# Transformer block with four representations, attention and tile-routed table update

A Trainium2 kernel in raw Bass, and a series of changes to it. Each change is traced through the code, then its result is given.

`run_batches` walks 16 batches in a software pipeline, and each trip has 16 slots, one per attention group and key tile. `SLOT_STEPS` lists each slot's steps: score matmuls (`S`), row-maximum matmuls (`M`), other matmul units (`U`) in two `ps_u` banks, and the drains of those units (`E`). PE issues the matmuls, ScalarE does exponentials, copies and affine steps, VectorE does maxima, statistics, normalisation and routing, and GpSimd does gathers and layer-norm coefficients. A final part after the loop transposes one-hot tile choices, looks up table rows with matmuls, prepares token cells on VectorE, and scatters the deltas into the output with an adding DMA. In the loop, semaphores whose expected counts are computed from batch, group and row order the transfers between engines.

## The kernel

This version passes the check below. Parts that the changes do not touch are left out, as marked.

~~~python
from contextlib import ExitStack
import numpy as np
import concourse.bass as bass
from concourse import mybir
F32 = mybir.dt.float32
F32R = mybir.dt.float32r
BF16 = mybir.dt.bfloat16
I32 = mybir.dt.int32
ALU = mybir.AluOpType
ACT = mybir.ActivationFunctionType
X_AXIS = mybir.AxisListType.X
P = 128
B = 16
T = 512
C = 128
R = 4
H, DH = 16, 32
G = 4
HG = H // G
KT = T // P
SLOTS = G * KT
NT = 64
DS = 8
CL = 8
GRID = 16
LN_EPS = 1e-5
BIG = 1e30
SCORE_ROWS = 3 * DH
SHIFT_ROWS = SCORE_ROWS + 2
UNITS = [
    [("V3", 0)],
    [("OUT0", -1)],
    [("OUT1", -1)],
    [("MT1", 0), ("OUT2", -1), ("OUT3", -1)],
    [("Q3", 0)],
    [("K3", 0), ("ZT0", 1)],
    [("ZT1", 1), ("ZT2", 1), ("ZT3", 1)],
    [("MT2", 0), ("Q0", 1)],
    [("K0", 1), ("EX", 2)],
    [("Q1", 1)],
    [("SEL0T", 2), ("CONV", 2)],
    [("MT3", 0), ("K1", 1), ("EXT0", 2)],
    [("Q2", 1), ("XCT", 2)],
    [("K2", 1), ("V0", 1)],
    [("V1", 1), ("SEL1T", 2)],
    [("MT0", 1), ("V2", 1), ("EXT1", 2)],
]
ORDER = [u for slot in UNITS for u in slot]
BANK = {name: k % 2 for k, (name, _) in enumerate(ORDER)}
PARTS = {"Q": KT, "K": KT, "V": KT, "O": KT, "C": 3}
MAX_STEPS = [[(1, s) for s in range(3, 6)], [(1, s) for s in range(6, 11)], [(1, s) for s in range(11, 16)],
             [(2, s) for s in range(0, 3)]]
LN2_SLOT = [2, 4]
NORM_SLOT = [4, 6, 8, 11]
SIGN_SLOT = [5, 7, 9, 12]
ROUTE_SLOT = [6, 9, 11, 14]
PICK_SLOT = [7, 10, 13, 15]
RELOAD_SLOT = 13
IDS_SLOT = 0
GATHER_SLOT = 3
EMBED_SLOT = 6
SEL_NORM_SLOT = [10, 14]
STATS_SLOT = [15, 1]
LN1_SLOT = 2
Z_SLOT = [3, 4]
SEL_EXP_SLOT = [9, 13]
def interleave(a, b):
    keyed = [((k + 0.5) / len(x), which, step) for which, x in enumerate((a, b)) for k, step in enumerate(x)]
    return [step for _, _, step in sorted(keyed, key=lambda e: e[:2])]
def order_of_slots():
    slots = []
    for t in range(SLOTS):
        parts = [("U", name, off, p) for name, off in UNITS[t] for p in range(PARTS.get(name[0], 1))]
        rest = interleave([("M", *m) for m in MAX_STEPS[t % KT]], parts)
        few = 1 if len(rest) < 8 else 2
        steps = [("S", 0), ("S", 1)] + rest[:2] + [("S", 2)] + rest[2:2 + few] + [("S", 3)] + rest[2 + few:]
        slots.append(steps)
    ordered = []
    for steps in slots:
        outs = {}
        for k, (kind, *unit) in enumerate(steps):
            if kind == "U" and unit[2] == PARTS.get(unit[0][0], 1) - 1:
                at = min(k + 3, len(steps))
                for ahead in range(k + 1, at):
                    if steps[ahead][0] == "U" and BANK[steps[ahead][1]] == BANK[unit[0]]:
                        at = ahead
                        break
                outs.setdefault(at, []).append(("E", unit[0], unit[1]))
        ordered.append([s for k in range(len(steps) + 1) for s in outs.get(k, []) + steps[k:k + 1]])
    return ordered
SLOT_STEPS = order_of_slots()
FRONT_LOADS = 6
CONST_LOADS = 14
AHEAD = 4
FRONT_STEPS = 5
LN1_STEPS = 8
LN2_STEPS = 19
CHOOSE_STEPS = 9
ROUTE_STEPS = 17
def run_batches(eng, batch):
    for b in range(-2, 2):
        batch(b)
    with eng.Fori(2, B - 2) as b:
        batch(b)
    for b in range(B - 2, B + 1):
        batch(b)
def preparing(b, t, slot):
    return isinstance(b, int) and b == -1 and t == slot
def present(n):
    return not isinstance(n, int) or 0 <= n < B
def wait(eng, sem, value):
    if isinstance(value, int) and value <= 0:
        return
    eng.wait_ge(sem, value)
def apart(eng, carrier):
    eng.sem_inc(carrier, 1)
def build(nc, io):
    with ExitStack() as ctx:
        def sb(name, shape, dt=F32):
            return ctx.enter_context(nc.sbuf_tensor(name, shape, dt))
        def ps(name, shape):
            return ctx.enter_context(nc.psum_tensor(name, shape, F32))
        def sem(name):
            return ctx.enter_context(nc.semaphore(name))
# ... lines 125 to 194 left out
        def onehots(n):
            return xf[:, n % 2, 0:R * NT].rearrange("p (r t) -> p r t", t=NT)
        def onehot_t4(n):
            return (prob, v, attn_t, back_h)[n // 4][0:NT, n % 4, :]
        def onehot_t(n, r):
            return onehot_t4(n)[:, r * P:(r + 1) * P]
        def by_token(buf):
            return buf.rearrange("p a b -> p (a b)").rearrange("p (k j) -> p k j", j=DS)
        def grids(buf):
            return buf.rearrange("p (r j g) -> p r j g", r=R, j=DS)
# ... lines 205 to 210 left out
        def work(n):
            return grids(h_rest[:, n % 2, :])
        def mask(n):
            return grids(recip[:, :] if n % 2 else h_rest[:, 2, :])
# ... lines 215 to 304 left out
        def wait_bank(pe, b, name):
            at = [u for u, _ in ORDER].index(name)
            for back in range(1, 3 * len(ORDER)):
                k = at - back
                turn, k = k // len(ORDER), k % len(ORDER)
                before, offset = ORDER[k]
                if BANK[before] == BANK[name] and present(b + turn + offset):
                    s, per, within = freed[before]
                    wait(pe, s, (b + turn + offset) * per + within)
                    return
        def unit_bank(name):
            return ps_u[:, BANK[name], :]
        def h_tile(r):
            return h_emb[:, 2:2 + T] if r == 0 else h_rest[:, r - 1, :]
        def next_group(b, g, ahead=1):
            return (b, g + ahead) if g + ahead < G else (b + 1, g + ahead - G)
        def group_before(b, g):
            return (b, g - 1) if g > 0 else (b - 1, G - 1)
# ... lines 323 to 354 left out
            def prepare():
                sp.wait_ge(setup_vec, 5)
                sp.dma_start(recip[0:1, :].rearrange("o (t j) -> o t j", j=DS), tile_sign[:, :]).then_inc(sign_row, 16)
            def spill(n, r):
                sp.dma_start(out_rows[n, r], h_tile(r)).then_inc(spilled, 16)
# ... lines 360 to 374 left out
            def shift_rows(n, g):
                sp.wait_ge(shift_t_ready, n * G + g + 1)
                for part in range(2):
                    row = SCORE_ROWS + part
                    sp.dma_start(q_stack[row:row + 1, g, :, :].bitcast(F32).rearrange("o i (q c) -> o (i q) c", c=P),
                                 shift_t[part * 16:part * 16 + 16, :].bitcast(F32)).then_inc(shift_in, 16)
# ... lines 381 to 424 left out
        def _(pe):
            mm = nc.tensor.matmul
            def transposes(out, ins, n_cols=P):
                for j, a in enumerate(ins):
                    last = nc.tensor.transpose(out[:, j * n_cols:(j + 1) * n_cols], a, ident[:, :])
                return last
            def product3(out, lhs, rhs, c):
                for a, w in ((0, 0), (1, 0), (0, 1)):
                    last = mm(out, lhs(a), rhs(w), start=(c == 0 and a == w), stop=(c == KT - 1 and w == 1))
                return last
            def unit(b, name, n, part):
                bank = unit_bank(name)
                j = int(name[-1]) if name[-1].isdigit() else 0
                if part == 0:
                    if name == "EX":
                        pe.wait_ge(emb_ready, n + 1)
                    elif name in ("SEL0T", "SEL1T"):
                        pe.wait_ge(sel_ready, 2 * n + int(name[3]) + 1)
                    elif name == "CONV":
                        pe.wait_ge(h_emb_ready, n + 1)
                    elif name[:3] == "EXT":
                        pe.wait_ge(sel_t_ready, 2 * n + j + 1)
                    elif name == "XCT":
                        pe.wait_ge(conv_ready, n + 1)
                    elif name[:2] == "ZT":
                        pe.wait_ge(z_ready, R * n + R)
                    elif name[0] in "QKV":
                        pe.wait_ge(z_lo, KT * n + KT)
                    elif name[:3] == "OUT":
                        pe.wait_ge(attn_ready, G * n + G)
                    elif name[:2] == "MT":
                        pe.wait_ge(shift_ready, 2 * (G * n + j) + 2)
                    wait_bank(pe, b, name)
                if name == "EX":
                    transposes(bank, [emb[:, t, :] for t in range(KT)]).then_inc(front_mm, 1)
                elif name in ("SEL0T", "SEL1T"):
                    transposes(bank, [sel[:, t, :] for t in range(KT)]).then_inc(front_mm, 1)
                elif name == "CONV":
                    last = mm(bank, conv_w[:, part, :], h_emb[:, part:part + T], start=(part == 0), stop=(part == 2))
                    if part == 2:
                        last.then_inc(front_mm, 1)
                elif name[:3] == "EXT":
                    mm(bank, spos[:, j, :], sel_t[:, :], start=True, stop=True).then_inc(front_mm, 1)
                elif name == "XCT":
                    transposes(bank, [h_rest[:, 1, t * P:(t + 1) * P] for t in range(KT)]).then_inc(front_mm, 1)
                elif name[:2] == "ZT":
                    transposes(bank, [h_tile(r)[:, j * P:(j + 1) * P] for r in range(R)]).then_inc(z_mm, 1)
                elif name[0] in "QK":
                    w, done = (wq, q_mm) if name[0] == "Q" else (wk, k_mm)
                    last = product3(bank, lambda a: w[a][:, part, j * P:(j + 1) * P], lambda a: z_t[a][:, part, :], part)
                    if part == KT - 1:
                        last.then_inc(done, 1)
                elif name[0] == "V":
                    last = product3(bank, lambda a: z_t[a][:, part, j * P:(j + 1) * P], lambda a: wv[a][:, part, :], part)
                    if part == KT - 1:
                        last.then_inc(v_mm, 1)
                elif name[:3] == "OUT":
                    last = mm(bank, attn_t[:, part, j * P:(j + 1) * P], wo[:, part, :], start=(part == 0), stop=(part == KT - 1))
                    if part == KT - 1:
                        last.then_inc(out_mm, 1)
                elif name[:2] == "MT":
                    nc.tensor.transpose(bank[0:2 * HG * KT, 0:P], shift[:, :].bitcast(F32), ident[:, :]).then_inc(shift_mm, 1)
            def batch(b):
                for t in range(SLOTS):
# ... lines 489 to 491 left out
                    for step in SLOT_STEPS[t]:
                        mn, mg = next_group(b, g, step[1]) if step[0] == "M" else (B, 0)
                        if present(mn):
                            s = step[2]
                            i, qt = divmod(s, KT)
                            if s == 0:
                                pe.wait_ge(q_stack_in, 80 * (G * mn + mg + 1))
                                pe.wait_ge(k_stack_in, 80 * (G * mn + mg + 1))
                            wait(pe, max_ready, 64 * mn + 16 * mg + s - 1)
                            mm(ps_m[:, s % 2, :], q_stack[0:SCORE_ROWS, mg, i, qt * P:(qt + 1) * P],
                               k_stack[0:SCORE_ROWS, mg, i, :], start=True, stop=True).then_inc(max_mm, 1)
                        elif step[0] == "S" and present(b):
                            i = step[1]
                            if kt == 0 and i == 0:
                                pe.wait_ge(shift_in, 32 * (G * b + g + 1))
                            wait(pe, prob_ready, 64 * b + 4 * t + i - 1)
                            mm(ps_t[:, i % 2, :], k_stack[0:SHIFT_ROWS, g, i, kt * P:(kt + 1) * P],
                               q_stack[0:SHIFT_ROWS, g, i, :], start=True, stop=True).then_inc(score_mm, 1)
                        elif step[0] == "U" and present(b + step[2]):
                            unit(b, step[1], b + step[2], step[3])
                    if present(b):
                        if g == 0:
                            pe.wait_ge(v_ready, KT * b + kt + 1)
                        if kt == 0:
                            wait(pe, raw_ready, G * b + g)
                        for i in range(HG):
                            hh = HG * g + i
# ... lines 519 to 525 left out
            def prepare():
                pe.wait_ge(sign_row, 16)
                pe.wait_ge(setup_vec, 2)
                mm(unit_bank("EX"), ones[0:1, :], recip[0:1, :], start=True, stop=True).then_inc(sign_bcast, 1)
                pe.wait_ge(setup_vec, 6)
                pe.wait_ge(weight_in, 16 * 4)
# ... lines 532 to 546 left out
                    pe.wait_ge(fin_act, n - 1)
                for r in range(R):
                    last = nc.tensor.transpose(ps_u[0:NT, n % 2, r * P:(r + 1) * P], onehots(n)[:, r, :], ident[:, :])
                last.then_inc(fin_pe, 1)
            pe.wait_ge(fin_vec, 1 + B)
            def rows_of(n):
                pe.wait_ge(fin_act, n + 1)
                for r in range(R):
                    k = 3 * (n * R + r)
                    bank = (ps_s, ps_v)[n // AHEAD % 2]
                    last = mm(bank[:, k:k + 3], onehot_t(n, r), table[:, 256:259], start=True, stop=True)
                return last
            for n in range(AHEAD):
                last = rows_of(n)
            last.then_inc(fin_tok, 1)
            for n in range(B):
                pair = (ps_t, ps_m)[n % 2]
                if n >= 2:
                    pe.wait_ge(fin_free, n - 1)
                for r in range(R):
                    last = mm(pair[:, r // 2, (r % 2) * 256:(r % 2) * 256 + 256], onehot_t(n, r), table[:, 0:256],
                              start=True, stop=True)
                last.then_inc(fin_tab, 1)
                if n + AHEAD < B:
                    last = rows_of(n + AHEAD)
                    if n % AHEAD == AHEAD - 1:
                        last.then_inc(fin_tok, 1)
        @block.scalar
        def _(act):
            a = nc.scalar.activation
            def prepare():
                act.wait_ge(weight_in, 16 * 4)
                for src, dst in ((prob, wq), (v, wk), (attn_t, wv)):
                    a(dst[0][:, :, :], src[:, :, :], ACT.Copy).then_inc(weight_hi, 1)
                act.wait_ge(const_in, 16 * CONST_LOADS)
            def z_tiles(n, half):
                act.wait_ge(ln1_pool, LN1_STEPS * (n + 1))
                act.wait_ge(spilled, 64 * (n + 1))
                for r in range(2 * half, 2 * half + 2):
                    a(h_tile(r), h_tile(r), ACT.Identity, bias=shift1[:, r:r + 1],
                      scale=rstd1[:, r:r + 1]).then_inc(z_ready, 1)
            def sel_exps(n, which, src):
                act.wait_ge(sel_max, 2 * n + which + 1)
                wait(act, front_mm, 7 * n + (2 if which else -1))
                for t in range(KT):
                    last = a(sel[:, t, :], src[:, t, :], ACT.Exp, bias=sel_stat[:, 1, t:t + 1],
                             accum_out=sel_stat[:, 2, t:t + 1])
                last.then_inc(sel_exp, 1)
            def unit(b, name, n):
                bank = unit_bank(name)
                j = int(name[-1]) if name[-1].isdigit() else 0
                if name == "EX":
                    act.wait_ge(front_mm, 7 * n + 1)
                    wait(act, z_mm, KT * n)
                    a(h_emb[:, 2:2 + T].rearrange("c (p t) -> c t p", t=KT),
                      bank.rearrange("c (t p) -> c t p", t=KT), ACT.Copy).then_inc(h_emb_ready, 1)
                elif name in ("SEL0T", "SEL1T"):
                    j = int(name[3])
                    act.wait_ge(front_mm, 7 * n + (6 if j else 2))
                    wait(act, front_mm, 7 * n + (4 if j else 0))
                    a(sel_t[:, :], bank, ACT.Copy).then_inc(sel_t_ready, 1)
                elif name[:3] == "EXT":
                    act.wait_ge(front_mm, 7 * n + (7 if j else 4))
                    wait(act, z_mm, KT * n)
                    out = h_rest[:, 2 * j, :]
                    if j == 0:
                        out, bank = out.rearrange("c (p t) -> c t p", t=KT), bank.rearrange("c (t p) -> c t p", t=KT)
                    a(out, bank, ACT.Copy).then_inc(ext_ready, 1)
                elif name == "CONV":
                    act.wait_ge(front_mm, 7 * n + 3)
                    wait(act, z_mm, KT * n)
                    a(h_rest[:, 1, :], bank, ACT.Identity, bias=conv_b[:, 0:1]).then_inc(conv_ready, 1)
                elif name[:2] == "ZT":
                    act.wait_ge(z_mm, KT * n + j + 1)
                    wait(act, k_mm, G * n)
                    wait(act, v_mm, KT * n)
                    a(z_t[0][:, j, :], bank, ACT.Copy).then_inc(z_hi, 1)
                elif name[0] in "QK":
                    which = "QK".index(name[0])
                    act.wait_ge((q_mm, k_mm)[which], G * n + j + 1)
                    wait(act, (q_stack_in, k_stack_in)[which], 80 * (G * n + j))
                    a(qk_part[0][:, which, :], bank, ACT.Identity, bias=bqk[:, which, j:j + 1]).then_inc(qk_hi_ready, 1)
                elif name[0] == "V":
                    act.wait_ge(v_mm, KT * n + j + 1)
                    wait(act, attn_mm, 16 * (n - 1) + 12 + j + 1)
                    a(v[:, j, :], bank, ACT.Copy).then_inc(v_ready, 1)
                elif name[:2] == "MT":
                    act.wait_ge(shift_mm, G * n + j + 1)
                    wait(act, shift_in, 32 * (G * n + j))
                    a(shift_t[:, :], bank[0:2 * HG * KT, 0:P], ACT.Copy).then_inc(shift_t_ready, 1)
            def raw(n, g):
                if not present(n):
                    return
                act.wait_ge(attn_mm, 16 * n + 4 * g + 4)
                wait(act, attn_ready, G * n + g)
                a(recip[:, :], ps_s[:, :], ACT.Copy)
                wait(act, out_mm, R * n)
                a(attn_t[:, g, :], ps_v[:, :], ACT.Copy).then_inc(raw_ready, 1)
            def stages(b, t):
                if t in Z_SLOT and present(b + 1):
                    z_tiles(b + 1, Z_SLOT.index(t))
                if t == SEL_EXP_SLOT[0] and present(b + 2):
                    sel_exps(b + 2, 0, emb)
                if t == SEL_EXP_SLOT[1] and present(b + 2):
                    act.wait_ge(front_mm, 7 * (b + 2) + 5)
                    sel_exps(b + 2, 1, unit_bank("XCT").rearrange("p (t c) -> p t c", t=KT))
                n = b - 1
                if present(n) and t in NORM_SLOT:
                    r = NORM_SLOT.index(t)
                    act.wait_ge(ln2_pool, LN2_STEPS * (2 * n + r // 2 + 1))
                    wait(act, route_vec, ROUTE_STEPS * (R * n + r - 2) + CHOOSE_STEPS + 1)
                    a(xf[:, r % 2, :], back_h[:, r, :], ACT.Identity, bias=coef[:, r, 3:4],
                      scale=coef[:, r, 2:3]).then_inc(xn_ready, 1)
                    act.wait_ge(xn_ready, R * n + r + 1)
                    a(back_h[:, r, :], back_h[:, r, :], ACT.Identity, bias=coef[:, r, 1:2],
                      scale=coef[:, r, 0:1]).then_inc(base_ready, 1)
                if present(n) and t in SIGN_SLOT:
                    r = SIGN_SLOT.index(t)
                    act.wait_ge(xf_ready, R * n + r + 1)
                    wait(act, route_vec, ROUTE_STEPS * (R * n + r - 2) + 1)
                    a(sign[:, r % 2, :], xf[:, r % 2, :], ACT.Sign).then_inc(sign_ready, 1)
            def batch(b):
                for t in range(SLOTS):
                    if preparing(b, t, 0):
                        prepare()
                    for step in SLOT_STEPS[t]:
                        if step[0] == "S" and present(b):
                            i = step[1]
                            act.wait_ge(score_mm, 64 * b + 4 * t + i + 1)
                            if i == 0:
                                wait(act, attn_mm, 16 * b + t)
                            a(prob[:, i, :], ps_t[:, i % 2, :], ACT.Exp, scale=float(DH) ** -0.5).then_inc(prob_ready, 1)
                        if step == ("S", 3):
# ... lines 680 to 691 left out
        def _(dve):
# ... lines 693 to 699 left out
            def prepare():
                dve.wait_ge(const_in, 16 * CONST_LOADS)
                vec.reduce_sum(mean_slope[:, :], table[:, 128:256].rearrange("t (j g) -> t j g", g=GRID), X_AXIS).then_inc(setup_vec, 1)
                dve.wait_ge(setup_vec, 3)
                vec.tensor_scalar(tile_sign[:, :], mean_slope[:, :], 0.0, None, ALU.is_lt).then_inc(setup_vec, 1)
                dve.wait_ge(setup_vec, 4)
                vec.scalar_tensor_tensor(tile_sign[:, :], mean_slope[:, :], 0.0, tile_sign[:, :],
# ... lines 707 to 712 left out
                dve.wait_ge(bias_mm, 1)
                vec.tensor_tensor(bout[:, :], unit_bank("EX"), bout[:, :], ALU.add).then_inc(setup_vec, 1)
                for k, (src, dst) in enumerate(((prob, wq), (v, wk), (attn_t, wv))):
                    dve.wait_ge(weight_hi, k + 1)
                    vec.tensor_tensor(dst[1][:, :, :], src[:, :, :], dst[0][:, :, :].bitcast(F32), ALU.subtract).then_inc(weight_lo, 1)
                dve.wait_ge(weight_lo, 3)
            def embed(n):
                dve.wait_ge(rows_in, 64 * (n + 1))
                vec.scalar_tensor_tensor(emb[:, :, :], emb[:, :, :], float(np.sqrt(np.float32(C))), posenc[:, :, :],
                                         ALU.mult, ALU.add).then_inc(emb_ready, 1)
            def chain(n, k, ins):
                ins.then_inc(front_vec, 1)
                dve.wait_ge(front_vec, FRONT_STEPS * n + k)
            def selection_max(n, which, src):
                chain(n, 2 * which + 1, vec.reduce_max(sel_stat[:, 0, :], src, X_AXIS))
                ins = vec.tensor_scalar(sel_stat[:, 1, :], sel_stat[:, 0, :], -1.0, None, ALU.mult)
                ins.then_inc(sel_max, 1)
            def selection_norm(n, which):
                dve.wait_ge(sel_exp, 2 * n + which + 1)
                chain(n, 2 * which + 2, vec.reciprocal(sel_stat[:, 3, :], sel_stat[:, 2, :]))
                vec.tensor_tensor(sel[:, :, :], sel[:, :, :], sel_stat[:, 3, :].unsqueeze(2).to_broadcast([P, KT, C]),
                                  ALU.mult).then_inc(sel_ready, 1)
            def unit(b, name, n):
                bank = unit_bank(name)
                j = int(name[-1]) if name[-1].isdigit() else 0
                if name == "EX":
                    dve.wait_ge(emb_ready, n + 1)
                    selection_max(n, 0, emb[:, :, :])
                elif name == "XCT":
                    dve.wait_ge(front_mm, 7 * n + 5)
                    selection_max(n, 1, bank.rearrange("p (t c) -> p t c", t=KT))
                elif name[:2] == "ZT":
                    dve.wait_ge(z_hi, KT * n + j + 1)
                    vec.tensor_tensor(z_t[1][:, j, :], bank, z_t[0][:, j, :].bitcast(F32), ALU.subtract).then_inc(z_lo, 1)
                elif name[0] in "QK":
                    which = "QK".index(name[0])
                    dve.wait_ge(qk_hi_ready, 8 * n + 2 * j + which + 1)
                    vec.scalar_tensor_tensor(qk_part[1][:, which, :], bank, bqk[:, which, j:j + 1],
                                             qk_part[0][:, which, :].bitcast(F32), ALU.add, ALU.subtract).then_inc(qk_lo_ready, 1)
                elif name[:3] == "OUT":
                    dve.wait_ge(out_mm, R * n + j + 1)
                    dve.wait_ge(bout_added, R * n + R)
                    vec.tensor_tensor(back_h[:, j, :], bank, back_h[:, j, :], ALU.add).then_inc(h2_ready, 1)
                    dve.wait_ge(h2_ready, R * n + j + 1)
                    vec.bn_stats(stats2[:, j, :], back_h[:, j, :]).then_inc(ln2_stats, 1)
                    dve.wait_ge(ln2_stats, 2 * (R * n + j) + 1)
                    wait(dve, ln2_pool, LN2_STEPS * (2 * (n - 1) + j // 2 + 1))
                    apart(dve, dve_carrier)
                    vec.bn_aggr(mv2[:, j, :], stats2[:, j, :]).then_inc(ln2_stats, 1)
            def ln1_first(n):
                dve.wait_ge(h_emb_ready, n + 1)
                dve.wait_ge(conv_ready, n + 1)
                dve.wait_ge(ext_ready, 2 * n + 1)
                for r in range(R - 1):
                    vec.bn_stats(stats1[:, r, :], h_tile(r))
            def ln1_last(n):
                dve.wait_ge(ext_ready, 2 * n + 2)
                chain(n, 5, vec.bn_stats(stats1[:, R - 1, :], h_tile(R - 1)))
                wait(dve, ln1_pool, LN1_STEPS * n)
                apart(dve, dve_carrier)
                for r in range(R):
                    last = vec.bn_aggr(mv1[:, r, :], stats1[:, r, :])
                last.then_inc(ln1_stats, 1)
            def route(n, r):
                first = ROUTE_STEPS * (R * n + r)
                done = [0]
                def step(ins):
                    done[0] += 1
                    ins.then_inc(route_vec, 1)
                    return first + done[0]
# ... lines 783 to 794 left out
                yield step(vec.reduce_max(key_max[:, :], key[:, :], X_AXIS))
                wait(dve, masked, R * n + r - 1)
                yield step(vec.tensor_scalar(onehot[:, r % 2, :], key[:, :], key_max[:, 0:1], None, ALU.is_equal))
                yield step(vec.tensor_tensor(picked[:, :], onehot[:, r % 2, :], iota_tile[:, :], ALU.mult))
# ... lines 799 to 804 left out
                def step(ins):
                    done[0] += 1
                    ins.then_inc(route_vec, 1)
                    return first + done[0]
# ... lines 809 to 822 left out
            def routing(b, t):
                for slot, stage in ((PICK_SLOT, pick), (ROUTE_SLOT, route)):
                    if t in slot and present(b - 1):
                        for count in stage(b - 1, slot.index(t)):
                            yield
                            dve.wait_ge(route_vec, count)
            def batch(b):
                for t in range(SLOTS):
# ... lines 831 to 835 left out
                        selection_norm(b + 2, SEL_NORM_SLOT.index(t))
                    if kt == KT - 1 and present(mn):
                        dve.wait_ge(max_ready, 16 * group + 16)
                        wait(dve, shift_mm, group)
                        vec.tensor_scalar(shift[:, 0:16], row_max[:, mg % 2, :], -1.0, None, ALU.mult).then_inc(shift_ready, 1)
                        dve.wait_ge(shift_ready, 2 * group + 1)
                        vec.scalar_tensor_tensor(shift[:, 16:32], row_max[:, mg % 2, :], -1.0, shift[:, 0:16].bitcast(F32),
                                                 ALU.mult, ALU.subtract).then_inc(shift_ready, 1)
                    between = routing(b, t)
                    if kt == 0:
                        normed = 0
                    norm_goal = 0 if not present(an) else HG if kt > 0 or ag == G - 1 else HG // 2
                    for step in SLOT_STEPS[t]:
                        if step[0] == "M":
                            mn, mg = next_group(b, g, step[1])
                            if present(mn):
                                k = step[2]
                                dve.wait_ge(max_mm, 64 * mn + 16 * mg + k + 1)
                                if k == 0:
                                    wait(dve, shift_ready, 2 * (G * mn + mg - 1))
                                vec.reduce_max(row_max[:, mg % 2, k:k + 1], ps_m[:, k % 2, :], X_AXIS).then_inc(max_ready, 1)
                        if step[0] == "M" or step == ("S", 3):
                            if normed < norm_goal:
                                if normed == 0:
                                    dve.wait_ge(raw_ready, G * an + ag + 1)
                                cols = slice(normed * P, (normed + 1) * P)
                                vec.reciprocal(recip[:, cols], recip[:, cols]).then_inc(recip_ready, 1)
                                normed += 1
                                if normed == HG:
                                    dve.wait_ge(recip_ready, 16 * an + 4 * ag + 4)
                                    vec.tensor_tensor(attn_t[:, ag, :], attn_t[:, ag, :], recip[:, :], ALU.mult).then_inc(attn_ready, 1)
                            else:
                                next(between, None)
                        elif step[0] == "E" and present(b + step[2]):
                            unit(b, step[1], b + step[2])
                        elif step[0] == "S" or step[0] == "U":
                            next(between, None)
                    assert normed >= norm_goal
                    for _ in between:
                        pass
                    if t == STATS_SLOT[0] and present(b + 2):
                        ln1_first(b + 2)
                    if t == STATS_SLOT[1] and present(b + 1):
                        ln1_last(b + 1)
                    if preparing(b, t, STATS_SLOT[1]):
                        prepare()
                    if t == EMBED_SLOT and present(b + 2):
# ... lines 883 to 886 left out
            def step(ins):
                ins.then_inc(fin_vec, 1)
                chain_end[0] += 1
                dve.wait_ge(fin_vec, chain_end[0])
# ... lines 891 to 893 left out
                vec.tensor_tensor(onehots(n), iota_tile[:, :].unsqueeze(1).to_broadcast([P, R, NT]),
                                  tile_idx[:, n, :].unsqueeze(2).to_broadcast([P, R, NT]), ALU.is_equal).then_inc(fin_vec, 1)
                chain_end[0] += 1
            dve.wait_ge(fin_pe, 1)
            vec.reduce_max(table[:, 258:259], ps_m[0:NT, 0, 0:P], X_AXIS)
            step(vec.tensor_reduce(table[:, 257:258], ps_m[0:NT, 1, 0:P], X_AXIS, ALU.min))
            step(vec.tensor_tensor(place[:, :, :], row_base[:, :, :], tile_idx[:, :, :], ALU.add))
            def prepare_tokens(n0, n1):
                rows = slice(n0 * R, n1 * R)
                step(vec.tensor_copy(tok[:, :, rows], (ps_s, ps_v)[n0 // AHEAD % 2][:, 3 * n0 * R:3 * n1 * R].rearrange("p (k c) -> p c k", c=3)))
                low, high = (tok[:, c, rows] for c in (1, 2))
                inv = span[:, rows]
                step(vec.tensor_tensor(inv, high, low, ALU.subtract))
                step(vec.tensor_scalar(inv, inv, 1e-8, None, ALU.add))
                step(vec.reciprocal(inv, inv))
                u = by_row(slices)[:, rows]
                wide = [P, (n1 - n0) * R, DS]
                step(vec.tensor_tensor(u, u, low.unsqueeze(2).to_broadcast(wide), ALU.subtract))
                step(vec.tensor_tensor(u, u, inv.unsqueeze(2).to_broadcast(wide), ALU.mult))
                step(vec.tensor_scalar(u, u, 0.0, float(np.float32(1.0 - 1e-6)), ALU.max, ALU.min))
                step(vec.tensor_scalar(u, u, float(GRID), None, ALU.mult))
                step(vec.tensor_copy(cell_int[:, rows], u))
                step(vec.tensor_copy(cell[:, rows], cell_int[:, rows]))
                step(vec.tensor_tensor(above[:, rows], cell[:, rows], u, ALU.is_gt))
                step(vec.tensor_tensor(cell[:, rows], cell[:, rows], above[:, rows], ALU.subtract))
                step(vec.tensor_tensor(u, u, cell[:, rows], ALU.subtract))
            def by_row(buf):
                return buf[:, :, :, :].rearrange("p b r j -> p (b r) j")
            def count(ins):
                ins.then_inc(fin_vec, 1)
                chain_end[0] += 1
                return chain_end[0]
            masked_at = 0
            for n in range(B + 1):
                if n < B and n % AHEAD == 0:
                    dve.wait_ge(fin_tok, n // AHEAD + 1)
                    prepare_tokens(n, n + AHEAD)
                if n < B:
                    rows = slice(n * R, (n + 1) * R)
                    shape = [P, R, DS, GRID]
                    tab = (ps_t, ps_m)[n % 2][:, :, :].rearrange("p a (h s j g) -> p (a h) s j g", h=2, s=2, g=GRID)
                    w = work(n)
                    dve.wait_ge(fin_tab, n + 1)
                    sloped = count(vec.tensor_tensor(w, tab[:, :, 1], by_row(slices)[:, rows].unsqueeze(3).to_broadcast(shape), ALU.mult))
                    vec.tensor_tensor(mask(n), cell[:, rows].unsqueeze(3).to_broadcast(shape),
                                      iota_grid[:, :].unsqueeze(1).unsqueeze(1).to_broadcast(shape), ALU.is_equal)
# ... lines 940 to 957 left out
        def _(pool):
            gp = nc.gpsimd
            def gather(n):
                pool.wait_ge(ids_in, 16 * (n + 1))
                if not isinstance(n, int) or n > 0:
                    pool.wait_ge(front_mm, 7 * (n - 1) + 1)
                    pool.wait_ge(sel_exp, 2 * (n - 1) + 1)
                apart(pool, pool_carrier)
                for t in range(KT):
                    gp.indirect_dma_start(out=emb[:, t, :], out_offset=None, in_=io["emb_table"],
                                          in_offset=bass.IndirectOffsetOnAxis(ap=token_ids[:, t:t + 1], axis=0)).then_inc(rows_in, 16)
            def rsqrt(step, dst, src, tmp, width):
                step(gp.tensor_tensor(dst, src, expo[:, 0:width], ALU.pow))
                step(gp.tensor_tensor(tmp, dst, dst, ALU.mult))
                step(gp.tensor_tensor(tmp, tmp, src, ALU.mult))
                apart(pool, pool_carrier)
                step(gp.tensor_scalar(tmp, tmp, -0.5, 1.5, ALU.mult, ALU.add))
                step(gp.tensor_tensor(dst, dst, tmp, ALU.mult))
            def stepper(sem_, first):
                done = [0]
                def step(ins):
                    done[0] += 1
                    ins.then_inc(sem_, 1)
                    pool.wait_ge(sem_, first + done[0])
                return step, done
            def ln1(n):
                pool.wait_ge(ln1_stats, n + 1)
                wait(pool, z_ready, R * n)
                step, done = stepper(ln1_pool, LN1_STEPS * n)
                apart(pool, pool_carrier)
                step(gp.tensor_scalar(scr1[:, 0, :], mv1[:, :, 1], LN_EPS, None, ALU.add))
                rsqrt(step, rstd1[:, :], scr1[:, 0, :], scr1[:, 1, :], R)
                step(gp.tensor_tensor(shift1[:, :], mv1[:, :, 0], rstd1[:, :], ALU.mult))
                apart(pool, pool_carrier)
                step(gp.tensor_scalar(shift1[:, :], shift1[:, :], -1.0, None, ALU.mult))
                assert done[0] == LN1_STEPS
            def ln2(n, pair):
                r = slice(2 * pair, 2 * pair + 2)
                pool.wait_ge(ln2_stats, 2 * (R * n + 2 * pair + 2))
                wait(pool, base_ready, R * (n - 1) + 2 * pair + 2)
                step, done = stepper(ln2_pool, LN2_STEPS * (2 * n + pair))
                mean, var = mv2[:, r, 0], mv2[:, r, 1]
                s, a, tmp, c = (scr2[:, 2 * k:2 * k + 2] for k in range(4))
                apart(pool, pool_carrier)
                step(gp.tensor_scalar(s, var, LN_EPS, None, ALU.add))
                rsqrt(step, a, s, tmp, 2)
                step(gp.tensor_tensor(s, var, a, ALU.mult))
                step(gp.tensor_tensor(s, s, a, ALU.mult))
                apart(pool, pool_carrier)
                step(gp.tensor_scalar(s, s, LN_EPS, None, ALU.add))
                rsqrt(step, c, s, tmp, 2)
                step(gp.tensor_tensor(coef[:, r, 2], a, c, ALU.mult))
                apart(pool, pool_carrier)
                step(gp.tensor_scalar(coef[:, r, 0], a, 1.0, None, ALU.add))
                apart(pool, pool_carrier)
                step(gp.tensor_scalar(tmp, mean, -1.0, None, ALU.mult))
                step(gp.tensor_tensor(coef[:, r, 1], tmp, a, ALU.mult))
                step(gp.tensor_tensor(coef[:, r, 3], tmp, coef[:, r, 2], ALU.mult))
                assert done[0] == LN2_STEPS
            def affine(n, r):
                pool.wait_ge(xn_ready, R * n + r + 1)
                x = xf[:, r % 2, :]
                gp.tensor_tensor(x, x, gamma[:, :], ALU.mult).then_inc(xg_ready, 1)
                pool.wait_ge(xg_ready, R * n + r + 1)
                gp.tensor_tensor(x, x, beta[:, :], ALU.add).then_inc(xf_ready, 1)
            def signed(n, r):
                pool.wait_ge(sign_ready, R * n + r + 1)
                s = sign[:, r % 2, :]
                gp.tensor_tensor(s, s, slope_sign[:, :], ALU.mult).then_inc(signed_ready, 1)
            def mask_xf(n, r):
                pool.wait_ge(route_vec, ROUTE_STEPS * (R * n + r) + CHOOSE_STEPS)
                x = xf[:, r % 2, :].rearrange("p (t j) -> p t j", j=DS)
                gp.tensor_tensor(x, x, onehot[:, r % 2, :].unsqueeze(2).to_broadcast([P, NT, DS]), ALU.mult).then_inc(masked, 1)
            def batch(b):
                for t in range(SLOTS):
# ... lines 1033 to 1042 left out
                    if t == RELOAD_SLOT + 1 and present(b):
                        pool.wait_ge(back_in, 64 * (b + 1))
                        for r in range(R):
                            gp.tensor_tensor(back_h[:, r, :], back_h[:, r, :], bout[:, :], ALU.add).then_inc(bout_added, 1)
            def prepare():
                pool.wait_ge(setup_vec, 8)
                pool.wait_ge(const_in, 16 * CONST_LOADS)
            run_batches(pool, batch)
            pool.wait_ge(base_out, 64 * B)
            rows8 = io["out"].rearrange("b s (t j) -> (b s t) j", j=DS)
            for n in range(B):
                pool.wait_ge(fin_delta, n + 1)
                for r in range(R):
                    gp.indirect_dma_start(out=rows8, out_offset=bass.IndirectOffsetOnAxis(ap=place[:, n, r:r + 1], axis=0),
                                          in_=delta[:, n, r, :], in_offset=None, compute_op=ALU.add).then_inc(scattered, 16)
def kernel(**inputs):
    import concourse.bacc as bacc
# ... lines 1060 to 1083 left out
    for name, a in data.items():
        a = np.ascontiguousarray(a)
        arrays[f"in_{name}"] = a
        io[name] = nc.dram_tensor(f"in_{name}", a.shape, mybir.dt.from_np(a.dtype), kind="ExternalInput").ap()
    io["out"] = nc.dram_tensor("out_h", (B, R * P, T), F32, kind="ExternalOutput").ap()
# ... lines 1089 to 1091 left out
~~~

## The check

Each version is built for the chip and then run in the instruction-level simulator with its race detector on. The run must end, and the outputs must be finite and agree with the reference within bounds. A version can fail by a data race (a PSUM bank conflict among them), a semaphore race, a deadlock, NaN or inf, wrong values, a read of memory that it has not written, or a refusal by the build. The simulator fills memory that was never written with NaN and refuses most reads of bytes that still belong to an earlier tile.

## Change 1, to the kernel above

~~~diff
--- before.py
+++ after.py
@@ -842,9 +842,7 @@
                         vec.scalar_tensor_tensor(shift[:, 16:32], row_max[:, mg % 2, :], -1.0, shift[:, 0:16].bitcast(F32),
                                                  ALU.mult, ALU.subtract).then_inc(shift_ready, 1)
                     between = routing(b, t)
-                    if kt == 0:
-                        normed = 0
-                    norm_goal = 0 if not present(an) else HG if kt > 0 or ag == G - 1 else HG // 2
+                    normed = 0 if kt == 0 and present(an) else HG + 1
                     for step in SLOT_STEPS[t]:
                         if step[0] == "M":
                             mn, mg = next_group(b, g, step[1])
@@ -855,7 +853,7 @@
                                     wait(dve, shift_ready, 2 * (G * mn + mg - 1))
                                 vec.reduce_max(row_max[:, mg % 2, k:k + 1], ps_m[:, k % 2, :], X_AXIS).then_inc(max_ready, 1)
                         if step[0] == "M" or step == ("S", 3):
-                            if normed < norm_goal:
+                            if normed < HG:
                                 if normed == 0:
                                     dve.wait_ge(raw_ready, G * an + ag + 1)
                                 cols = slice(normed * P, (normed + 1) * P)
@@ -870,7 +868,7 @@
                             unit(b, step[1], b + step[2])
                         elif step[0] == "S" or step[0] == "U":
                             next(between, None)
-                    assert normed >= norm_goal
+                    assert normed >= HG
                     for _ in between:
                         pass
                     if t == STATS_SLOT[0] and present(b + 2):
~~~

The change puts all HG reciprocals of an attention group, and the multiply into `attn_t`, into the slot with `kt == 0`, and drops `norm_goal`. Two things are to be checked: whether every slot with `kt == 0` holds at least HG steps that are `M` or `("S", 3)`, and whether `raw_ready` can reach `G * an + ag + 1` without any vector step placed behind that wait.

`HG` is `H // G` = 4. With `kt == 0`, `MAX_STEPS` gives three `M` steps, `s` = 3, 4 and 5, and every slot has one `("S", 3)`. Vector's test looks at the step alone, not at `present(mn)`, so four steps serve four reciprocals. The fourth issues the multiply once `recip_ready` is `16 * an + 4 * ag + 4`. In other slots `normed` is 5, so `assert normed >= HG` holds everywhere.

`raw` waits for `attn_mm`, which counts PE's earlier slots, and for `attn_ready` at `G * n + g`, the preceding group's multiply, issued four slots earlier by vector. Its third wait, `out_mm` at `R * n`, comes from `OUT0` to `OUT3` in slots 1 to 3, before slot 4 needs it.

The first of vector's four steps is `M` with `s` = 3, and its reduction precedes the `raw_ready` wait. PE's `s` = 4 and 5 ask for 3 and 4 reductions, both present. `V3`, `Q3`, `K0`, `EX`, `Q2` and `XCT` follow same-bank units drained in earlier slots. The wait itself stood at this step before the change, and nothing behind it is needed.

Verdict: it passes the check.

Result: the version passed the check.

## Change 2, on top of change 1

~~~diff
--- before.py
+++ after.py
@@ -33,8 +33,8 @@
     [("OUT1", -1)],
     [("MT1", 0), ("OUT2", -1), ("OUT3", -1)],
     [("Q3", 0)],
-    [("K3", 0), ("ZT0", 1)],
-    [("ZT1", 1), ("ZT2", 1), ("ZT3", 1)],
+    [("K3", 0)],
+    [("ZT0", 1), ("ZT1", 1), ("ZT2", 1), ("ZT3", 1)],
     [("MT2", 0), ("Q0", 1)],
     [("K0", 1), ("EX", 2)],
     [("Q1", 1)],
@@ -62,7 +62,7 @@
 SEL_NORM_SLOT = [10, 14]
 STATS_SLOT = [15, 1]
 LN1_SLOT = 2
-Z_SLOT = [3, 4]
+Z_SLOT = [3, 5]
 SEL_EXP_SLOT = [9, 13]
 def interleave(a, b):
     keyed = [((k + 0.5) / len(x), which, step) for which, x in enumerate((a, b)) for k, step in enumerate(x)]
~~~

The change moves unit `ZT0` from slot 5 to slot 6, beside the other `ZT` units, and the second half of `z_tiles` from slot 4 to slot 5. Two things are to be checked: whether `z_ready` reaches `R * n + R` without ScalarE needing PE work queued behind `ZT0`, and whether each `ps_u` bank is drained through `z_lo` before `ZT2` or `ZT3` overwrites it.

`z_tiles` raises `z_ready` twice per half, so slots 3 and 5 supply all `R` = 4 increments before slot 6. It waits for `ln1_pool` and `spilled`. `ln1` needs `ln1_last` from slot 1 and `z_ready` at `R * n` from the previous trip; the spills read `h_tile` contents drained in that trip. ScalarE's exponentials and `K3` drain in slot 5 use matmuls that PE issues in slot 5. All of this PE work stands ahead of `ZT0`.

Slot 6 now reads `S`, `S`, `M`, `ZT0`, `S`, `M`, `ZT1`, `S`, `M`, `ZT2`, `M`, `ZT3`, `M`. `ORDER` is unchanged: `ZT0` and `ZT2` are entries 8 and 10, bank 0; `ZT1` and `ZT3` are 9 and 11, bank 1. `order_of_slots` puts the drain of `ZT0` before `ZT1` and that of `ZT1` before `ZT2`.

`wait_bank` leads from `ZT2` to `ZT0` and from `ZT3` to `ZT1`; the change does not touch the `freed` table that it reads. Vector's subtract waits for `z_hi`, ScalarE's copy, before it raises `z_lo`, so both readers have finished. The `M` and `S` steps ahead of each drain are issued before the unit that waits, so no circle forms.

Verdict: it passes the check.

Result: the version passed the check.

## Change 3, on top of change 2

~~~diff
--- before.py
+++ after.py
@@ -50,10 +50,10 @@
 PARTS = {"Q": KT, "K": KT, "V": KT, "O": KT, "C": 3}
 MAX_STEPS = [[(1, s) for s in range(3, 6)], [(1, s) for s in range(6, 11)], [(1, s) for s in range(11, 16)],
              [(2, s) for s in range(0, 3)]]
-LN2_SLOT = [2, 4]
-NORM_SLOT = [4, 6, 8, 11]
-SIGN_SLOT = [5, 7, 9, 12]
-ROUTE_SLOT = [6, 9, 11, 14]
+LN2_SLOT = [2, 3, 4, 5]
+NORM_SLOT = [3, 6, 8, 11]
+SIGN_SLOT = [4, 7, 9, 12]
+ROUTE_SLOT = [5, 9, 11, 14]
 PICK_SLOT = [7, 10, 13, 15]
 RELOAD_SLOT = 13
 IDS_SLOT = 0
@@ -91,7 +91,7 @@
 SLOT_STEPS = order_of_slots()
 FRONT_LOADS = 6
 CONST_LOADS = 14
-AHEAD = 4
+EARLY = 4
 FRONT_STEPS = 5
 LN1_STEPS = 8
 LN2_STEPS = 19
@@ -553,12 +553,12 @@
                 pe.wait_ge(fin_act, n + 1)
                 for r in range(R):
                     k = 3 * (n * R + r)
-                    bank = (ps_s, ps_v)[n // AHEAD % 2]
-                    last = mm(bank[:, k:k + 3], onehot_t(n, r), table[:, 256:259], start=True, stop=True)
+                    last = mm(ps_s[:, k:k + 3], onehot_t(n, r), table[:, 256:259], start=True, stop=True)
                 return last
-            for n in range(AHEAD):
+            for n in range(EARLY):
                 last = rows_of(n)
             last.then_inc(fin_tok, 1)
+            each = (B - EARLY) // EARLY
             for n in range(B):
                 pair = (ps_t, ps_m)[n % 2]
                 if n >= 2:
@@ -567,9 +567,10 @@
                     last = mm(pair[:, r // 2, (r % 2) * 256:(r % 2) * 256 + 256], onehot_t(n, r), table[:, 0:256],
                               start=True, stop=True)
                 last.then_inc(fin_tab, 1)
-                if n + AHEAD < B:
-                    last = rows_of(n + AHEAD)
-                    if n % AHEAD == AHEAD - 1:
+                if n < EARLY:
+                    for m in range(EARLY + n * each, EARLY + (n + 1) * each):
+                        last = rows_of(m)
+                    if n == EARLY - 1:
                         last.then_inc(fin_tok, 1)
         @block.scalar
         def _(act):
@@ -653,7 +654,7 @@
                 n = b - 1
                 if present(n) and t in NORM_SLOT:
                     r = NORM_SLOT.index(t)
-                    act.wait_ge(ln2_pool, LN2_STEPS * (2 * n + r // 2 + 1))
+                    act.wait_ge(ln2_pool, LN2_STEPS * (R * n + r + 1))
                     wait(act, route_vec, ROUTE_STEPS * (R * n + r - 2) + CHOOSE_STEPS + 1)
                     a(xf[:, r % 2, :], back_h[:, r, :], ACT.Identity, bias=coef[:, r, 3:4],
                       scale=coef[:, r, 2:3]).then_inc(xn_ready, 1)
@@ -756,7 +757,7 @@
                     dve.wait_ge(h2_ready, R * n + j + 1)
                     vec.bn_stats(stats2[:, j, :], back_h[:, j, :]).then_inc(ln2_stats, 1)
                     dve.wait_ge(ln2_stats, 2 * (R * n + j) + 1)
-                    wait(dve, ln2_pool, LN2_STEPS * (2 * (n - 1) + j // 2 + 1))
+                    wait(dve, ln2_pool, LN2_STEPS * (R * (n - 1) + j + 1))
                     apart(dve, dve_carrier)
                     vec.bn_aggr(mv2[:, j, :], stats2[:, j, :]).then_inc(ln2_stats, 1)
             def ln1_first(n):
@@ -898,7 +899,7 @@
             step(vec.tensor_tensor(place[:, :, :], row_base[:, :, :], tile_idx[:, :, :], ALU.add))
             def prepare_tokens(n0, n1):
                 rows = slice(n0 * R, n1 * R)
-                step(vec.tensor_copy(tok[:, :, rows], (ps_s, ps_v)[n0 // AHEAD % 2][:, 3 * n0 * R:3 * n1 * R].rearrange("p (k c) -> p c k", c=3)))
+                step(vec.tensor_copy(tok[:, :, rows], ps_s[:, 3 * n0 * R:3 * n1 * R].rearrange("p (k c) -> p c k", c=3)))
                 low, high = (tok[:, c, rows] for c in (1, 2))
                 inv = span[:, rows]
                 step(vec.tensor_tensor(inv, high, low, ALU.subtract))
@@ -923,9 +924,9 @@
                 return chain_end[0]
             masked_at = 0
             for n in range(B + 1):
-                if n < B and n % AHEAD == 0:
-                    dve.wait_ge(fin_tok, n // AHEAD + 1)
-                    prepare_tokens(n, n + AHEAD)
+                if n in (0, EARLY):
+                    dve.wait_ge(fin_tok, 1 if n == 0 else 2)
+                    prepare_tokens(n, EARLY if n == 0 else B)
                 if n < B:
                     rows = slice(n * R, (n + 1) * R)
                     shape = [P, R, DS, GRID]
@@ -989,28 +990,27 @@
                 apart(pool, pool_carrier)
                 step(gp.tensor_scalar(shift1[:, :], shift1[:, :], -1.0, None, ALU.mult))
                 assert done[0] == LN1_STEPS
-            def ln2(n, pair):
-                r = slice(2 * pair, 2 * pair + 2)
-                pool.wait_ge(ln2_stats, 2 * (R * n + 2 * pair + 2))
-                wait(pool, base_ready, R * (n - 1) + 2 * pair + 2)
-                step, done = stepper(ln2_pool, LN2_STEPS * (2 * n + pair))
-                mean, var = mv2[:, r, 0], mv2[:, r, 1]
-                s, a, tmp, c = (scr2[:, 2 * k:2 * k + 2] for k in range(4))
+            def ln2(n, r):
+                pool.wait_ge(ln2_stats, 2 * (R * n + r) + 2)
+                wait(pool, base_ready, R * (n - 1) + r + 1)
+                step, done = stepper(ln2_pool, LN2_STEPS * (R * n + r))
+                mean, var = mv2[:, r, 0:1], mv2[:, r, 1:2]
+                s, a, tmp, c = (scr2[:, k:k + 1] for k in range(4))
                 apart(pool, pool_carrier)
                 step(gp.tensor_scalar(s, var, LN_EPS, None, ALU.add))
-                rsqrt(step, a, s, tmp, 2)
+                rsqrt(step, a, s, tmp, 1)
                 step(gp.tensor_tensor(s, var, a, ALU.mult))
                 step(gp.tensor_tensor(s, s, a, ALU.mult))
                 apart(pool, pool_carrier)
                 step(gp.tensor_scalar(s, s, LN_EPS, None, ALU.add))
-                rsqrt(step, c, s, tmp, 2)
-                step(gp.tensor_tensor(coef[:, r, 2], a, c, ALU.mult))
+                rsqrt(step, c, s, tmp, 1)
+                step(gp.tensor_tensor(coef[:, r, 2:3], a, c, ALU.mult))
                 apart(pool, pool_carrier)
-                step(gp.tensor_scalar(coef[:, r, 0], a, 1.0, None, ALU.add))
+                step(gp.tensor_scalar(coef[:, r, 0:1], a, 1.0, None, ALU.add))
                 apart(pool, pool_carrier)
                 step(gp.tensor_scalar(tmp, mean, -1.0, None, ALU.mult))
-                step(gp.tensor_tensor(coef[:, r, 1], tmp, a, ALU.mult))
-                step(gp.tensor_tensor(coef[:, r, 3], tmp, coef[:, r, 2], ALU.mult))
+                step(gp.tensor_tensor(coef[:, r, 1:2], tmp, a, ALU.mult))
+                step(gp.tensor_tensor(coef[:, r, 3:4], tmp, coef[:, r, 2:3], ALU.mult))
                 assert done[0] == LN2_STEPS
             def affine(n, r):
                 pool.wait_ge(xn_ready, R * n + r + 1)
~~~

The change runs `ln2` per row in slots 2 to 5, and prepares final tokens in two parts, with `rows_of` writing only `ps_s`. Two things are to be checked: whether the later `rows_of` matmuls into `ps_s` are ordered after the vector copy of its first part into `tok`, and whether every `ln2_pool` and `ln2_stats` wait matches one `ln2` call per row.

`rows_of` waits only for `fin_act` at `n + 1`, and its matmuls write `ps_s[:, k:k + 3]` for all 16 values of `n`. The first four calls fill columns 0 to 47, and the last raises `fin_tok` to 1. For `n` = 0, PE then issues the table matmuls into `pair` and, with `each` = 3, `rows_of(4)` to `rows_of(6)` into columns 48 to 83 of `ps_s`. `fin_free` is first asked for at `n >= 2`.

Vector waits for `fin_tok` at 1 and copies columns 0 to 47 into `tok`. No wait holds these matmuls until that copy ends. The columns are disjoint, yet `ps_s` has the 512 fp32 columns of `recip`, one 2 KiB bank, and both sides span 128 partitions. The Trainium skill, page "PSUM — Partial Sum Buffer", states that such a write and read collide even at disjoint columns, without arbitration.

The `ln2` counts do fit: 19 steps per row against `LN2_STEPS * (R * n + r + 1)`, and two `ln2_stats` increments per row. The token copy remains unordered against PE's writes to its bank.

Verdict: it fails with a data race.

Result: the version failed with a data race.

~~~text
PsumBankConflict: PSUM bank conflict (core 0): DVE READ(ps_s) and the earlier PE WRITE(ps_s) both use PSUM bank 7, partitions 0-31, and nothing orders them: the earlier instruction is PE instruction #7408 and engine DVE is only synchronized with PE instructions through #7399. Two engines may not access one 2048-byte PSUM bank within the same 32-partition quadrant at the same time, reads included and whether or not their bytes overlap (here partitions 0-127 on PE and 0-127 on DVE): the bank is one single-ported RAM per partition and the hardware does not arbitrate. On trn2 the NEFF runs to completion and NRT reports TRAINIUM_NC_ERROR_TYPE_PSUM_COLLISION (NRT_EXEC_COMPLETED_WITH_ERR, code 1004), a colliding read can return corrupted data and a colliding Activation or DVE write is mostly dropped; measured for every pairing of a PE write, an Activation read or write and a DVE read or write in one block, clean across quadrants and across banks. Order the two with a semaphore wait, or put them on different banks. (neuron-cc's scheduler fences such pairs, in a pass concourse does not run; Tile serializes the accesses to each PSUM bank.)
[cut]
~~~

## Change 4, on top of change 2

~~~diff
--- before.py
+++ after.py
@@ -50,10 +50,10 @@
 PARTS = {"Q": KT, "K": KT, "V": KT, "O": KT, "C": 3}
 MAX_STEPS = [[(1, s) for s in range(3, 6)], [(1, s) for s in range(6, 11)], [(1, s) for s in range(11, 16)],
              [(2, s) for s in range(0, 3)]]
-LN2_SLOT = [2, 4]
-NORM_SLOT = [4, 6, 8, 11]
-SIGN_SLOT = [5, 7, 9, 12]
-ROUTE_SLOT = [6, 9, 11, 14]
+LN2_SLOT = [2, 3, 4, 5]
+NORM_SLOT = [3, 6, 8, 11]
+SIGN_SLOT = [4, 7, 9, 12]
+ROUTE_SLOT = [5, 9, 11, 14]
 PICK_SLOT = [7, 10, 13, 15]
 RELOAD_SLOT = 13
 IDS_SLOT = 0
@@ -91,7 +91,7 @@
 SLOT_STEPS = order_of_slots()
 FRONT_LOADS = 6
 CONST_LOADS = 14
-AHEAD = 4
+EARLY = 4
 FRONT_STEPS = 5
 LN1_STEPS = 8
 LN2_STEPS = 19
@@ -553,12 +553,13 @@
                 pe.wait_ge(fin_act, n + 1)
                 for r in range(R):
                     k = 3 * (n * R + r)
-                    bank = (ps_s, ps_v)[n // AHEAD % 2]
+                    bank = ps_s if n < EARLY else ps_v
                     last = mm(bank[:, k:k + 3], onehot_t(n, r), table[:, 256:259], start=True, stop=True)
                 return last
-            for n in range(AHEAD):
+            for n in range(EARLY):
                 last = rows_of(n)
             last.then_inc(fin_tok, 1)
+            each = (B - EARLY) // EARLY
             for n in range(B):
                 pair = (ps_t, ps_m)[n % 2]
                 if n >= 2:
@@ -567,9 +568,10 @@
                     last = mm(pair[:, r // 2, (r % 2) * 256:(r % 2) * 256 + 256], onehot_t(n, r), table[:, 0:256],
                               start=True, stop=True)
                 last.then_inc(fin_tab, 1)
-                if n + AHEAD < B:
-                    last = rows_of(n + AHEAD)
-                    if n % AHEAD == AHEAD - 1:
+                if n < EARLY:
+                    for m in range(EARLY + n * each, EARLY + (n + 1) * each):
+                        last = rows_of(m)
+                    if n == EARLY - 1:
                         last.then_inc(fin_tok, 1)
         @block.scalar
         def _(act):
@@ -653,7 +655,7 @@
                 n = b - 1
                 if present(n) and t in NORM_SLOT:
                     r = NORM_SLOT.index(t)
-                    act.wait_ge(ln2_pool, LN2_STEPS * (2 * n + r // 2 + 1))
+                    act.wait_ge(ln2_pool, LN2_STEPS * (R * n + r + 1))
                     wait(act, route_vec, ROUTE_STEPS * (R * n + r - 2) + CHOOSE_STEPS + 1)
                     a(xf[:, r % 2, :], back_h[:, r, :], ACT.Identity, bias=coef[:, r, 3:4],
                       scale=coef[:, r, 2:3]).then_inc(xn_ready, 1)
@@ -756,7 +758,7 @@
                     dve.wait_ge(h2_ready, R * n + j + 1)
                     vec.bn_stats(stats2[:, j, :], back_h[:, j, :]).then_inc(ln2_stats, 1)
                     dve.wait_ge(ln2_stats, 2 * (R * n + j) + 1)
-                    wait(dve, ln2_pool, LN2_STEPS * (2 * (n - 1) + j // 2 + 1))
+                    wait(dve, ln2_pool, LN2_STEPS * (R * (n - 1) + j + 1))
                     apart(dve, dve_carrier)
                     vec.bn_aggr(mv2[:, j, :], stats2[:, j, :]).then_inc(ln2_stats, 1)
             def ln1_first(n):
@@ -898,7 +900,7 @@
             step(vec.tensor_tensor(place[:, :, :], row_base[:, :, :], tile_idx[:, :, :], ALU.add))
             def prepare_tokens(n0, n1):
                 rows = slice(n0 * R, n1 * R)
-                step(vec.tensor_copy(tok[:, :, rows], (ps_s, ps_v)[n0 // AHEAD % 2][:, 3 * n0 * R:3 * n1 * R].rearrange("p (k c) -> p c k", c=3)))
+                step(vec.tensor_copy(tok[:, :, rows], ps_s[:, 3 * n0 * R:3 * n1 * R].rearrange("p (k c) -> p c k", c=3)))
                 low, high = (tok[:, c, rows] for c in (1, 2))
                 inv = span[:, rows]
                 step(vec.tensor_tensor(inv, high, low, ALU.subtract))
@@ -923,9 +925,9 @@
                 return chain_end[0]
             masked_at = 0
             for n in range(B + 1):
-                if n < B and n % AHEAD == 0:
-                    dve.wait_ge(fin_tok, n // AHEAD + 1)
-                    prepare_tokens(n, n + AHEAD)
+                if n in (0, EARLY):
+                    dve.wait_ge(fin_tok, 1 if n == 0 else 2)
+                    prepare_tokens(n, EARLY if n == 0 else B)
                 if n < B:
                     rows = slice(n * R, (n + 1) * R)
                     shape = [P, R, DS, GRID]
@@ -989,28 +991,27 @@
                 apart(pool, pool_carrier)
                 step(gp.tensor_scalar(shift1[:, :], shift1[:, :], -1.0, None, ALU.mult))
                 assert done[0] == LN1_STEPS
-            def ln2(n, pair):
-                r = slice(2 * pair, 2 * pair + 2)
-                pool.wait_ge(ln2_stats, 2 * (R * n + 2 * pair + 2))
-                wait(pool, base_ready, R * (n - 1) + 2 * pair + 2)
-                step, done = stepper(ln2_pool, LN2_STEPS * (2 * n + pair))
-                mean, var = mv2[:, r, 0], mv2[:, r, 1]
-                s, a, tmp, c = (scr2[:, 2 * k:2 * k + 2] for k in range(4))
+            def ln2(n, r):
+                pool.wait_ge(ln2_stats, 2 * (R * n + r) + 2)
+                wait(pool, base_ready, R * (n - 1) + r + 1)
+                step, done = stepper(ln2_pool, LN2_STEPS * (R * n + r))
+                mean, var = mv2[:, r, 0:1], mv2[:, r, 1:2]
+                s, a, tmp, c = (scr2[:, k:k + 1] for k in range(4))
                 apart(pool, pool_carrier)
                 step(gp.tensor_scalar(s, var, LN_EPS, None, ALU.add))
-                rsqrt(step, a, s, tmp, 2)
+                rsqrt(step, a, s, tmp, 1)
                 step(gp.tensor_tensor(s, var, a, ALU.mult))
                 step(gp.tensor_tensor(s, s, a, ALU.mult))
                 apart(pool, pool_carrier)
                 step(gp.tensor_scalar(s, s, LN_EPS, None, ALU.add))
-                rsqrt(step, c, s, tmp, 2)
-                step(gp.tensor_tensor(coef[:, r, 2], a, c, ALU.mult))
+                rsqrt(step, c, s, tmp, 1)
+                step(gp.tensor_tensor(coef[:, r, 2:3], a, c, ALU.mult))
                 apart(pool, pool_carrier)
-                step(gp.tensor_scalar(coef[:, r, 0], a, 1.0, None, ALU.add))
+                step(gp.tensor_scalar(coef[:, r, 0:1], a, 1.0, None, ALU.add))
                 apart(pool, pool_carrier)
                 step(gp.tensor_scalar(tmp, mean, -1.0, None, ALU.mult))
-                step(gp.tensor_tensor(coef[:, r, 1], tmp, a, ALU.mult))
-                step(gp.tensor_tensor(coef[:, r, 3], tmp, coef[:, r, 2], ALU.mult))
+                step(gp.tensor_tensor(coef[:, r, 1:2], tmp, a, ALU.mult))
+                step(gp.tensor_tensor(coef[:, r, 3:4], tmp, coef[:, r, 2:3], ALU.mult))
                 assert done[0] == LN2_STEPS
             def affine(n, r):
                 pool.wait_ge(xn_ready, R * n + r + 1)
~~~

The change runs `ln2` per row in slots 2 to 5, and prepares final tokens in two parts, with `rows_of` choosing `ps_s` or `ps_v` by `EARLY`. Two things are to be checked: whether the `ln2_pool`, `ln2_stats` and `base_ready` counts fit one `ln2` call per row, and whether `prepare_tokens` copies into `tok` from the bank where `rows_of` put those rows.

Vector raises `ln2_stats` twice per row, by `bn_stats` and `bn_aggr`, and `ln2(n, r)` waits for `2 * (R * n + r) + 2`. Its 19 steps start from `LN2_STEPS * (R * n + r)`, and ScalarE waits for `LN2_STEPS * (R * n + r + 1)`. ScalarE raises `base_ready` once per row after reading `coef`, and the pool waits for `R * (n - 1) + r + 1` before rewriting that row. These counts fit one call per row.

`rows_of` picks `bank = ps_s if n < EARLY else ps_v`. Rows of `n` = 0 to 3 land in `ps_s`, columns 0 to 47; rows of `n` = 4 to 15 land in `ps_v`, columns 48 to 191. `prepare_tokens` names `ps_s` in both calls. The call for `n` = 4 to 15 therefore copies `ps_s[:, 48:192]`.

Those columns were last filled in the attention loop, whose sums `raw` copies from `ps_s` into `recip`. They are written and finite, so nothing refuses the read. Vector takes old denominators as `low` and `high`, and twelve of the sixteen batches get wrong cells and deltas.

Verdict: it gives wrong values.

Result: the version gave wrong values.

~~~text
output 0 (16, 512, 512): relative error 3.943e-01 (under 2e-2 is asked for); farthest at (12, 55, 271): 19.029071807861328 for 194.407958984375
~~~

## Change 5, on top of change 2

~~~diff
--- before.py
+++ after.py
@@ -50,10 +50,10 @@
 PARTS = {"Q": KT, "K": KT, "V": KT, "O": KT, "C": 3}
 MAX_STEPS = [[(1, s) for s in range(3, 6)], [(1, s) for s in range(6, 11)], [(1, s) for s in range(11, 16)],
              [(2, s) for s in range(0, 3)]]
-LN2_SLOT = [2, 4]
-NORM_SLOT = [4, 6, 8, 11]
-SIGN_SLOT = [5, 7, 9, 12]
-ROUTE_SLOT = [6, 9, 11, 14]
+LN2_SLOT = [2, 3, 4, 5]
+NORM_SLOT = [3, 6, 8, 11]
+SIGN_SLOT = [4, 7, 9, 12]
+ROUTE_SLOT = [5, 9, 11, 14]
 PICK_SLOT = [7, 10, 13, 15]
 RELOAD_SLOT = 13
 IDS_SLOT = 0
@@ -91,7 +91,7 @@
 SLOT_STEPS = order_of_slots()
 FRONT_LOADS = 6
 CONST_LOADS = 14
-AHEAD = 4
+EARLY = 4
 FRONT_STEPS = 5
 LN1_STEPS = 8
 LN2_STEPS = 19
@@ -553,12 +553,13 @@
                 pe.wait_ge(fin_act, n + 1)
                 for r in range(R):
                     k = 3 * (n * R + r)
-                    bank = (ps_s, ps_v)[n // AHEAD % 2]
+                    bank = ps_s if n < EARLY else ps_v
                     last = mm(bank[:, k:k + 3], onehot_t(n, r), table[:, 256:259], start=True, stop=True)
                 return last
-            for n in range(AHEAD):
+            for n in range(EARLY):
                 last = rows_of(n)
             last.then_inc(fin_tok, 1)
+            each = (B - EARLY) // EARLY
             for n in range(B):
                 pair = (ps_t, ps_m)[n % 2]
                 if n >= 2:
@@ -567,9 +568,10 @@
                     last = mm(pair[:, r // 2, (r % 2) * 256:(r % 2) * 256 + 256], onehot_t(n, r), table[:, 0:256],
                               start=True, stop=True)
                 last.then_inc(fin_tab, 1)
-                if n + AHEAD < B:
-                    last = rows_of(n + AHEAD)
-                    if n % AHEAD == AHEAD - 1:
+                if n < EARLY:
+                    for m in range(EARLY + n * each, EARLY + (n + 1) * each):
+                        last = rows_of(m)
+                    if n == EARLY - 1:
                         last.then_inc(fin_tok, 1)
         @block.scalar
         def _(act):
@@ -653,7 +655,7 @@
                 n = b - 1
                 if present(n) and t in NORM_SLOT:
                     r = NORM_SLOT.index(t)
-                    act.wait_ge(ln2_pool, LN2_STEPS * (2 * n + r // 2 + 1))
+                    act.wait_ge(ln2_pool, LN2_STEPS * (R * n + r + 1))
                     wait(act, route_vec, ROUTE_STEPS * (R * n + r - 2) + CHOOSE_STEPS + 1)
                     a(xf[:, r % 2, :], back_h[:, r, :], ACT.Identity, bias=coef[:, r, 3:4],
                       scale=coef[:, r, 2:3]).then_inc(xn_ready, 1)
@@ -756,7 +758,7 @@
                     dve.wait_ge(h2_ready, R * n + j + 1)
                     vec.bn_stats(stats2[:, j, :], back_h[:, j, :]).then_inc(ln2_stats, 1)
                     dve.wait_ge(ln2_stats, 2 * (R * n + j) + 1)
-                    wait(dve, ln2_pool, LN2_STEPS * (2 * (n - 1) + j // 2 + 1))
+                    wait(dve, ln2_pool, LN2_STEPS * (R * (n - 1) + j + 1))
                     apart(dve, dve_carrier)
                     vec.bn_aggr(mv2[:, j, :], stats2[:, j, :]).then_inc(ln2_stats, 1)
             def ln1_first(n):
@@ -898,7 +900,7 @@
             step(vec.tensor_tensor(place[:, :, :], row_base[:, :, :], tile_idx[:, :, :], ALU.add))
             def prepare_tokens(n0, n1):
                 rows = slice(n0 * R, n1 * R)
-                step(vec.tensor_copy(tok[:, :, rows], (ps_s, ps_v)[n0 // AHEAD % 2][:, 3 * n0 * R:3 * n1 * R].rearrange("p (k c) -> p c k", c=3)))
+                step(vec.tensor_copy(tok[:, :, rows], (ps_s if n0 == 0 else ps_v)[:, 3 * n0 * R:3 * n1 * R].rearrange("p (k c) -> p c k", c=3)))
                 low, high = (tok[:, c, rows] for c in (1, 2))
                 inv = span[:, rows]
                 step(vec.tensor_tensor(inv, high, low, ALU.subtract))
@@ -923,9 +925,9 @@
                 return chain_end[0]
             masked_at = 0
             for n in range(B + 1):
-                if n < B and n % AHEAD == 0:
-                    dve.wait_ge(fin_tok, n // AHEAD + 1)
-                    prepare_tokens(n, n + AHEAD)
+                if n in (0, EARLY):
+                    dve.wait_ge(fin_tok, 1 if n == 0 else 2)
+                    prepare_tokens(n, EARLY if n == 0 else B)
                 if n < B:
                     rows = slice(n * R, (n + 1) * R)
                     shape = [P, R, DS, GRID]
@@ -989,28 +991,27 @@
                 apart(pool, pool_carrier)
                 step(gp.tensor_scalar(shift1[:, :], shift1[:, :], -1.0, None, ALU.mult))
                 assert done[0] == LN1_STEPS
-            def ln2(n, pair):
-                r = slice(2 * pair, 2 * pair + 2)
-                pool.wait_ge(ln2_stats, 2 * (R * n + 2 * pair + 2))
-                wait(pool, base_ready, R * (n - 1) + 2 * pair + 2)
-                step, done = stepper(ln2_pool, LN2_STEPS * (2 * n + pair))
-                mean, var = mv2[:, r, 0], mv2[:, r, 1]
-                s, a, tmp, c = (scr2[:, 2 * k:2 * k + 2] for k in range(4))
+            def ln2(n, r):
+                pool.wait_ge(ln2_stats, 2 * (R * n + r) + 2)
+                wait(pool, base_ready, R * (n - 1) + r + 1)
+                step, done = stepper(ln2_pool, LN2_STEPS * (R * n + r))
+                mean, var = mv2[:, r, 0:1], mv2[:, r, 1:2]
+                s, a, tmp, c = (scr2[:, k:k + 1] for k in range(4))
                 apart(pool, pool_carrier)
                 step(gp.tensor_scalar(s, var, LN_EPS, None, ALU.add))
-                rsqrt(step, a, s, tmp, 2)
+                rsqrt(step, a, s, tmp, 1)
                 step(gp.tensor_tensor(s, var, a, ALU.mult))
                 step(gp.tensor_tensor(s, s, a, ALU.mult))
                 apart(pool, pool_carrier)
                 step(gp.tensor_scalar(s, s, LN_EPS, None, ALU.add))
-                rsqrt(step, c, s, tmp, 2)
-                step(gp.tensor_tensor(coef[:, r, 2], a, c, ALU.mult))
+                rsqrt(step, c, s, tmp, 1)
+                step(gp.tensor_tensor(coef[:, r, 2:3], a, c, ALU.mult))
                 apart(pool, pool_carrier)
-                step(gp.tensor_scalar(coef[:, r, 0], a, 1.0, None, ALU.add))
+                step(gp.tensor_scalar(coef[:, r, 0:1], a, 1.0, None, ALU.add))
                 apart(pool, pool_carrier)
                 step(gp.tensor_scalar(tmp, mean, -1.0, None, ALU.mult))
-                step(gp.tensor_tensor(coef[:, r, 1], tmp, a, ALU.mult))
-                step(gp.tensor_tensor(coef[:, r, 3], tmp, coef[:, r, 2], ALU.mult))
+                step(gp.tensor_tensor(coef[:, r, 1:2], tmp, a, ALU.mult))
+                step(gp.tensor_tensor(coef[:, r, 3:4], tmp, coef[:, r, 2:3], ALU.mult))
                 assert done[0] == LN2_STEPS
             def affine(n, r):
                 pool.wait_ge(xn_ready, R * n + r + 1)
~~~

The change runs `ln2` per row in slots 2 to 5, and prepares final tokens in two parts, the first through `ps_s` and the second through `ps_v`. Two things are to be checked: whether `rows_of` and `prepare_tokens` agree on bank and `fin_tok` count for every `n`, and whether the per-row `ln2_pool`, `ln2_stats` and `base_ready` waits protect `mv2` and `coef` without a cycle.

`rows_of` writes columns `3 * (n * R + r)` onward, in `ps_s` for `n` = 0 to 3 and in `ps_v` for 4 to 15. `prepare_tokens(0, 4)` reads `ps_s[:, 0:48]`, and `prepare_tokens(4, 16)` reads `ps_v[:, 48:192]`. `fin_tok` becomes 1 after `rows_of(3)`. With `each` = 3, table turns 0 to 3 issue rows 4 to 15, and the last raises it to 2. The Trainium skill, page "TensorE: Matmul & The Clock Gate", states that matmuls complete in program order, so each count covers all earlier rows. During the first copy PE's row matmuls write only `ps_v`, and vector asks for 2 only at `n` = 4.

`OUT0` to `OUT3` drain in slots 1, 2, 3, 3, `LN2_SLOT` is 2, 3, 4, 5, and `NORM_SLOT` is 3, 6, 8, 11. Each `ln2` waits for its row's two `ln2_stats` increments, and each norm for that row's 19 steps, always from an earlier slot. Row 0's sign and route steps move to slots 4 and 5, still behind its norm in slot 3. `bn_aggr` rewrites `mv2[:, j, :]` after `ln2(n - 1, j)`, and `coef` is rewritten after `base_ready` of batch `n - 1`. Both backward waits point to the previous trip, so no cycle closes.

Verdict: it passes the check.

Result: the version passed the check.
